# A change to a kernel

A Trainium2 kernel in raw Bass. Each change is traced through the code before it is run; then its result is given, and at the end why.

## The inputs

From the reference program:

~~~python
kernel_name = 'mk_gnn_ffn_d2_gnn_r8_1ed52c'
~~~

The reference program's inputs, by name, type and shape:

~~~text
x: float32 [6250, 256]
src: int32 [106250]
dst: int32 [106250]
edge_weight: float32 [106250]
L0_gnn_W6: float32 [256, 256]
L0_gnn_b6: float32 [256]
L0_gnn_W7: float32 [256, 256]
L0_gnn_b7: float32 [256]
L0_gnn_Wp: float32 [256, 256]
L0_gnn_bp: float32 [256]
L0_ffn_Wr: float32 [256, 8]
L0_ffn_br: float32 [8]
L0_ffn_W1: float32 [8, 256, 512]
L0_ffn_b1: float32 [8, 512]
L0_ffn_W2: float32 [8, 512, 256]
L0_ffn_b2: float32 [8, 256]
L0_ffn_gamma: float32 [256]
L0_ffn_beta: float32 [256]
L1_gnn_W1: float32 [256, 256]
L1_gnn_b1: float32 [256]
L1_gnn_W2: float32 [256, 256]
L1_gnn_b2: float32 [256]
L1_ffn_gate_w: float32 [256, 8]
L1_ffn_gate_b: float32 [8]
L1_ffn_w1: float32 [8, 256, 1024]
L1_ffn_b1: float32 [8, 1024]
L1_ffn_w2: float32 [8, 1024, 256]
L1_ffn_b2: float32 [8, 256]
~~~

## The kernel

This version passes the check below. Parts that the changes do not touch are left out, as marked.

~~~python
import concourse.bass as bass
from concourse import mybir
from contextlib import ExitStack
N = 6250
D = 256
NE = 106250
P = 128
NT = -(-N // P)
NP = NT * P
LAST = N - (NT - 1) * P
U = 7
VR = 4
RL = 4 * U
GROUPS = ((0, 2), (2, 4), (4, 5), (5, 6), (6, 7))
NI = NT // U
KC = D // P
ROW1 = D + 4
Q = 4
RS_ = 8
# ... lines 20 to 23 left out
NC = -(-(-(-NE // P)) // 16) * 16
NGR = NC // Q
AHEAD = 4
# ... lines 27 to 34 left out
FIRST, LAP = 6, 12
assert FIRST + LAP * NI + 4 + U <= NBT
NG = -(-NE // (P * P)) * P // Q
BK = 4
# ... lines 39 to 51 left out
DONE = [max(0, ((g - 7) * 242) >> 10) for g in range(NGR)]
READY = [min([g for g in range(NGR) if DONE[g] > t], default=NGR) for t in range(NT)]
TAIL = min(t for t in range(NT) if READY[t] + AHEAD >= NGR)
EARLY = {READY[t] + AHEAD: t for t in range(TAIL)}
# ... lines 56 to 59 left out
    def __init__(self, sem, base=0):
        self.sem, self.base, self.k, self.i, self.per = sem, base, 0, None, 0
# ... lines 62 to 76 left out
def gnn_ffn(nc, x, src, dst, edge_weight, W6, b6, W7, b7, Wp, bp, Wr, br, W1a, b1a, W2a, b2a, gamma, beta,
            G1, g1, G2, g2, gate_w, gate_b, w1, b1, w2, b2, out):
    f32, i32, u32, i16, bf16 = (mybir.dt.float32, mybir.dt.int32, mybir.dt.uint32, mybir.dt.int16, mybir.dt.bfloat16)
    ALU, ACT, AX, ENG = mybir.AluOpType, mybir.ActivationFunctionType, mybir.AxisListType, mybir.EngineType
# ... lines 81 to 87 left out
    tab4 = nc.dram_tensor("tab4", [NP, D], f32).ap()
# ... lines 89 to 94 left out
    with ctx:
        def sb(name, shape, dt=f32):
            return ctx.enter_context(nc.sbuf_tensor(name, shape, dt))
        def sem(name):
            return ctx.enter_context(nc.semaphore(name))
        X = sb("X", [P, NT * D])
        ACC = sb("ACC", [P, (NT + 1) * D])
        WORK = sb("WORK", [P, 14912])
        SRC = sb("SRC", [P, EC], i32)
        DST = sb("DST", [P, EC])
        EW = sb("EW", [P, EC])
        NRM = sb("NRM", [P, EC])
        XIN = sb("XIN", [P, U * D])
        XT = sb("XT", [P, U * D])
        WA = sb("WA", [P, KC * D])
        WBC = sb("WBC", [P, 2 * KC * D])
        BA = sb("BA", [P, D])
# ... lines 112 to 116 left out
        ONE = sb("ONE", [P, P])
# ... lines 118 to 126 left out
        RS = sb("RS", [P, NT])
        SD = sb("SD", [P, NT])
        DINV = sb("DINV", [P, NT])
# ... lines 130 to 133 left out
        SSQ = sb("SSQ", [P, NT])
        NRV = sb("NRV", [P, NT])
# ... lines 136 to 138 left out
        DIX = sb("DIX", [P, Q])
        DRX = sb("DRX", [P, Q])
        PRD = sb("PRD", [P, 4 * Q])
        DRT = sb("DRT", [P, 4 * Q])
        DRI = sb("DRI", [P, 4 * Q])
# ... lines 144 to 149 left out
        ZERO = sb("ZERO", [P, 1])
# ... lines 151 to 163 left out
        PS = [PSA[:, b * 512:(b + 1) * 512] for b in range(8)]
# ... lines 165 to 206 left out
        TU = WORK[:, 2 * U * D:3 * U * D]
        H7T = [WORK[:, 5376 + k * KC * GT:5376 + (k + 1) * KC * GT] for k in range(2)]
        HID = [XIN, XT]
        RUN, RSM = [XIN[:, k * D:(k + 1) * D] for k in range(2)], XIN[:, 2 * D:2 * D + NT]
        RSL, NEG = XIN[:, 3 * D:3 * D + 1], XIN[:, 3 * D + 1:3 * D + 2]
        SFT = [WORK[:, 8960 + k * KC * GT:8960 + (k + 1) * KC * GT] for k in range(2)]
        FT = [WORK[:, 8960 + k * D:8960 + (k + 1) * D] for k in range(BK)]
# ... lines 214 to 219 stand in the diff
        XG = [WORK[:, RS_ * Q * ROW1 + k * D:RS_ * Q * ROW1 + (k + 1) * D] for k in range(2)]
        W1S = WORK[:, 0:2 * KC * F0]
        W2S = WORK[:, 2048:2048 + 2 * FC0 * D]
        XT0 = WORK[:, 4096:4096 + KC * GT]
        H0 = WORK[:, 5888:5888 + 2 * FC0 * GT]
        B2P = ACC[:, 0:2 * D]
# ... lines 226 to 251 left out
        s_x, s_e, s_w, s_par = sem("x_loaded"), sem("edges_loaded"), sem("weights_loaded"), sem("parameters_loaded")
# ... lines 253 to 263 left out
        s_dost, s_accz, s_zf = sem("degree_column_stored"), sem("sums_cleared"), sem("slots_cleared")
# ... lines 265 to 268 left out
        s_mm, s_od, s_stg = sem("product_ready"), sem("product_taken"), sem("tile_stored")
        s_st = [sem(f"stores_of_batch_{k}") for k in range(2)]
        s_put = sem("tile_staged")
        s_free, s_tick = sem("groups_summed"), sem("ticks")
        s_row = [sem(f"rows_gathered_{q}") for q in range(RS_)]
        s_rx = [sem(f"first_rows_gathered_{q}") for q in range(PX)]
        s_sel, s_mx = sem("selection_ready"), sem("selection_more")
        s_p, s_pe = sem("sums_ready"), sem("sums_more")
        s_vx, s_sums = sem("further_window_steps"), sem("layer_summed")
        s_ri, s_rr = sem("wide_group_indices"), sem("wide_group_rows")
        s_rp, s_rs = sem("wide_group_products"), sem("wide_group_roots")
        s_span = sem("windows_ready")
        s_prd, s_dr = sem("degree_products_ready"), sem("degree_roots_ready")
        s_nm, s_scl = sem("norms_ready"), sem("selection_scaled")
        s_u2, s_rd = sem("second_product"), sem("rows_redone")
# ... lines 284 to 297 stand in the diff
        s_b1 = sem("second_biases_loaded")
        s_nid = sem("numbers_ready")
# ... lines 300 to 308 left out
        s_dv = sem("vector_steps")
        dve = Count(s_dv)
        block = ctx.enter_context(nc.Block())
        TAB1, TAB2, TAB3, TAB4 = range(4)
# ... lines 313 to 326 left out
        def wait_rows(engine, layer, g):
            if in_x(layer, g):
                engine.wait_ge(s_rx[slot_of(layer, g)], 16 * Q * (g // ROUND + 1))
            else:
                engine.wait_ge(s_row[slot_of(layer, g)], 16 * Q * (turn_of(layer, g) // RS_ + 1))
# ... lines 332 to 337 left out
        def window_count(engine, g):
            return nc.values_load_multi_w_load_instructions(
                EXTRA[0:1, bass.ds(g, 1)], engines=(engine,), min_val=0, max_val=NP // W,
                skip_runtime_bounds_check_because="a count of windows of nodes")[1][0]
# ... lines 342 to 344 left out
        def sums(t):
            return ACC[:, t * D:(t + 1) * D]
        def turned(n):
            return 2 if n == 1 else BK
        def early_f(t):
# ... lines 350 to 359 stand in the diff
            return PS[t % BK][:, 0:D]
        def slot_6(t):
# ... lines 362 to 368 left out
        def counts_of(v, j):
            first, end = GROUPS[j]
# ... lines 371 to 381 left out
        def load_edges(engine, into, edges):
            nb, blk = NE // (P * P), P * P
            rr, tail = (NE - nb * blk) // P, NE % P
# ... lines 385 to 391 left out
        def _(sp):
# ... lines 393 to 401 left out
            def store_table(k, tab):
                for i in range(NI):
                    b = i % 2
                    for u in range(U):
                        t = U * i + u
                        sp.wait_ge(s_put, NT * k + t + 1)
                        sp.dma_start(tab[t * P:(t + 1) * P, 0:D], sums(t) if k >= TAB3 else stage(t)).then_inc(s_st[b], 16)
                    if i:
                        sp.wait_ge(s_st[1 - b], stores_before(k, 1 - b) + 16 * U * ((i - 1) // 2 + 1))
                        sp.sem_inc(s_stg, U)
                sp.wait_ge(s_st[0], stores_before(k, 0) + 16 * U * 4)
                sp.sem_inc(s_stg, U)
            def tile_landed(k, t):
                sp.wait_ge(s_st[t % 2], stores_before(k, t % 2) + 16 * (t // 2 + 1))
                sp.sem_inc(s_stg, 1)
            def store_tiles(k, tab):
                for t in range(NT):
                    if 2 <= t <= TAIL:
                        tile_landed(k, t - 2)
# ... lines 421 to 427 stand in the diff
                    sp.wait_ge(s_st[b], stores_before(k + 1, b))
                sp.sem_inc(s_stg, NT - TAIL)
            redone = sp.alloc_register("redone_rows")
            sp.reg_mov(redone, 1)
            def store_redone(tab):
                with sp.If(window_count(ENG.SP, NG + 1) > 0):
                    with sp.Fori(0, NT) as t:
                        sp.wait_ge(s_rd, sp.snap(redone))
                        sp.sem_inc(s_tick, 1)
                        sp.dma_start(tab[ts(t, P), 0:D], REDO_Y).then_inc(s_rs, 16)
                        sp.reg_add(redone, redone, 1)
                    sp.nop()
            sp.wait_ge(s_metad, 32)
            sp.dma_start(META.rearrange("p (r c) -> p r c", r=2),
                         meta_d.rearrange("(a r) c -> a r c", a=1).to_broadcast([P, 2, EC])).then_inc(s_metal, 16)
            sp.dma_start(WA[:, :].rearrange("p (k d) -> p k d", k=KC),
                         W6.rearrange("(k p) d -> p k d", p=P)).then_inc(s_w, 16)
            for sb_t, dr in ((BA, b6), (BC, bp), (GAM, gamma), (BET, beta)):
                sp.dma_start(sb_t[:, :], dr.rearrange("(a d) -> a d", a=1).to_broadcast([P, D])).then_inc(s_par, 16)
            sp.dma_start(GBS[:, :], gate_b.rearrange("(a d) -> a d", a=1).to_broadcast([P, E1])).then_inc(s_par, 16)
# ... lines 448 to 458 left out
            for k in range(CLEAR):
                sp.dma_start(slots_x[k * 16 * P:(k + 1) * 16 * P, :].rearrange("(t p) d -> p t d", p=P),
                             FILL[:, :].rearrange("p (a d) -> p a d", a=1).to_broadcast([P, 16, ROW1])).then_inc(s_zf, 16)
# ... lines 462 to 468 left out
            sp.dma_start(DIB[:, 0:NP], degrees_d[0:1, :].to_broadcast([P, NP])).then_inc(s_dibd, 16)
            with nc.allow_non_contiguous_dma(reason="6272 elements, once"):
                sp.dma_start(CNT[:, :], degrees_d[1:2, :].rearrange("a (t p) -> p (a t)", p=P)).then_inc(s_cld, 16)
            def load_rows_again():
                sp.wait_ge(s_free, 4 + 2 * ROUND)
# ... lines 474 to 477 left out
            sp.wait_ge(s_sums, 1)
            for sb_t, dr in ((WB, W7), (WC, Wp)):
                sp.dma_start(sb_t.rearrange("p (k d) -> p k d", k=KC),
                             dr.rearrange("(k p) d -> p k d", p=P)).then_inc(s_w, 16)
# ... lines 482 to 485 left out
            for k, e in enumerate(chosen):
                sp.dma_start(W1S[:, k * KC * F0:(k + 1) * KC * F0].rearrange("p (k f) -> p k f", k=KC),
                             W1a[bass.ds(e, 1), :, :].rearrange("e (k p) f -> p (e k) f", p=P)).then_inc(s_fw, 16)
                with nc.allow_non_contiguous_dma(reason="512 elements, once"):
                    sp.dma_start(B1S[:, k * FC0:(k + 1) * FC0],
                                 b1a[bass.ds(e, 1), :].rearrange("e (f p) -> p (e f)", p=P)).then_inc(s_fw, 16)
            for k, e in enumerate(chosen):
                sp.dma_start(W2S[:, k * FC0 * D:(k + 1) * FC0 * D].rearrange("p (k f) -> p k f", k=FC0),
                             W2a[bass.ds(e, 1), :, :].rearrange("e (k p) f -> p (e k) f", p=P)).then_inc(s_fl, 16)
# ... lines 495 to 505 stand in the diff
                             w1[e].rearrange("(k p) f -> p k f", p=P)).then_inc(s_lw[k], 16)
                sp.dma_start(W2L[:, k * FC1 * D:(k + 1) * FC1 * D].rearrange("p (k f) -> p k f", k=FC1),
                             w2[e].rearrange("(k p) f -> p k f", p=P)).then_inc(s_lw[k], 16)
                sp.dma_start(B2L[k][:, :], b2[e:e + 1, :].to_broadcast([P, D])).then_inc(s_lw[k], 16)
            for i in range(NI):
# ... lines 511 to 517 left out
            sp.wait_ge(s_tt, 4 * NT)
            load_expert(0)
            for k in range(RL // U):
                sp.wait_ge(s_sct[k], 16 * U * len(range(k, NI, RL // U)))
# ... lines 522 to 533 left out
        def _(po):
# ... lines 535 to 569 left out
            def hold(semaphore, value):
                po.wait_ge(semaphore, value)
                po.sem_inc(s_tick, 1)
            turn = po.alloc_register("wide_turn")
# ... lines 574 to 587 left out
            def table_stored(k):
                po.wait_ge(s_stg, NT * (k + 1))
            po.memset(EWO[:, :], 1.0).then_inc(s_ewo, 1)
            po.memset(DEGROW, 0.0).then_inc(s_accz, 1)
# ... lines 592 to 606 left out
            table_stored(TAB2)
            po.wait_ge(s_sums, 1)
            gather_edges(1, tab2, D)
            gather_wide(tab2, D)
            table_stored(TAB3)
# ... lines 612 to 617 stand in the diff
            gather_wide(tab4, D)
            po.wait_ge(s_zf, 16 * CLEAR)
# ... lines 620 to 630 left out
            po.wait_ge(s_by, 16 * NI)
            po.wait_ge(s_out, 16 * (NI + 1))
# ... lines 633 to 651 left out
        def _(pe):
# ... lines 653 to 701 left out
            pe.wait_ge(s_w, 16)
            more, turn = pe.alloc_register("more_windows"), pe.alloc_register("wide_rows")
# ... lines 704 to 720 left out
            def gate_node(n):
                if n < NT + KC:
                    pe.wait_ge(s_lc, n + 1)
                for c in range(KC):
                    last = pe.matmul(slot_g(n), XG[n % 2][:, c * P:(c + 1) * P] if n < NT + KC else ONE[:, :],
                                     GWS[:, c * EM:(c + 1) * EM], start=(c == 0), stop=(c == KC - 1))
                last.then_inc(s_gate, 1)
            def gate_step(g):
                n, turn = divmod(g, 3)
                if turn == 1 and n < NT + KC:
# ... lines 731 to 755 stand in the diff
                        last = pe.transpose(PS[0][:, c * P:(c + 1) * P], REDO[:, c * P:(c + 1) * P], IDN[:, :])
# ... lines 757 to 763 stand in the diff
                    wait_rows(pe, layer, g)
                    if layer == 0:
                        pe.wait_ge(s_scl, g + 1)
                    else:
                        pe.wait_ge(s_sel, NGR * (layer - 1) + g + 1)
# ... lines 769 to 784 stand in the diff
                            pe.wait_ge(s_rr, pe.snap(turn))
                            pe.nop()
                            pe.reg_add(turn, turn, 16 * Q)
                            with pe.Fori(0, extra):
                                pe.wait_ge(s_mx, pe.snap(more))
# ... lines 790 to 797 stand in the diff
                if t >= turned(n):
                    pe.wait_ge(s_ft, NT * n + t - turned(n) + 1)
# ... lines 800 to 818 stand in the diff
            pe.wait_ge(s_put, NT * (TAB2 + 1))
            sum_edges(1)
            def third_up(i):
                pe.wait_ge(s_ft, NT + U * (i + 1))
# ... lines 823 to 843 left out
            pe.wait_ge(s_w, 48)
# ... lines 845 to 905 left out
            pe.matmul(PS[7][:, 0:2], ONE[0:1, :], SM[0:1, 120:122], start=True, stop=True).then_inc(s_wabp, 1)
            pe.wait_ge(s_fw, 64)
            for i in range(NI):
                up_products(i)
                if not i:
# ... lines 911 to 920 stand in the diff
                if j:
                    pe.wait_ge(s_pos, j)
                pe.wait_ge(s_oh, j + 1)
                pe.matmul(gate_of(j)[:, 256:256 + b - a], TRI[:, :], counts_of(OH, j), start=True, stop=False)
                pe.matmul(gate_of(j)[:, 256:256 + b - a], ONE[:, :], counts_of(CUM, j), start=False, stop=True)\
# ... lines 926 to 929 left out
            for t in range(NT):
                if t + BK - 1 < NT:
                    turn_sums(t + BK - 1, 3)
                pe.wait_ge(s_ft, NT * 3 + t + 1)
# ... lines 934 to 990 left out
        def _(ac):
# ... lines 992 to 1004 left out
            def normalise_first(t):
                if t >= 2 * U and t % U == 0:
                    ac.wait_ge(s_stg, t - U)
                ac.activation(stage(t), X[:, t * D:(t + 1) * D], ACT.Identity, bias=NMR[:, t:t + 1],
                              scale=RS[:, t:t + 1]).then_inc(s_put, 1)
            ac.activation(SM[0:1, 126:127], EPSL[0:1, :], ACT.Sqrt)
            for b in range(NBT):
# ... lines 1012 to 1014 left out
                for j in range(HB - PB):
                    k, c = b % 2 * HB + j, HB * b + j
                    last = ac.activation(LOWW[:, k * LOW:(k + 1) * LOW], LO[:, k * LOW:(k + 1) * LOW], ACT.Copy,
                                         scale=EW[:, c:c + 1])
# ... lines 1019 to 1031 left out
            def roots(g):
                h = slice(Q * (g % 4), Q * (g % 4 + 1))
                ac.wait_ge(s_prd, g + 1)
                ac.activation(DRT[:, h], PRD[:, h], ACT.Sqrt, bias=EPSD[:, :]).then_inc(s_dr, 1)
            def scale_selection(g):
                ac.wait_ge(s_nm, g + 1)
                for j in range(Q):
                    part = SEL[g % NS][:, j * P:(j + 1) * P]
                    last = ac.activation(part, part, ACT.Copy, scale=NRM[:, Q * g + j:Q * g + j + 1])
                last.then_inc(s_scl, 1)
# ... lines 1042 to 1057 stand in the diff
                scale_selection(g)
            for g in range(NGR):
                if g + 3 < NGR:
                    roots(g + 3)
# ... lines 1062 to 1073 stand in the diff
            ac.reg_mov(turn, 1)
            with ac.If(window_count(ENG.Activation, NG) > 0):
                with ac.Fori(0, NGR) as g:
                    with ac.If(window_count(ENG.Activation, g) > 0):
                        ac.wait_ge(s_rp, ac.snap(turn))
                        ac.activation(DRT[:, 0:Q], PRD[:, 0:Q], ACT.Sqrt, bias=EPSD[:, :]).then_inc(s_rs, 1)
# ... lines 1080 to 1089 stand in the diff
            def copy_batch(i):
                if i >= 2:
                    ac.wait_ge(s_u3, 4 * (i - 1))
                for u in range(U):
                    copy_turned(by_block(SFT[i % 2])[:, :, u * P:(u + 1) * P], U * i + u, 1)
            for i in range(2):
                copy_batch(i)
            for n in range(4 * NI):
# ... lines 1098 to 1101 left out
                ac.activation(H7T[i % 2][:, fo * GT + hf * (GT // 2):fo * GT + (hf + 1) * (GT // 2)],
                              PS[n % 3][:, 0:GT // 2], ACT.Relu, bias=B7C[:, fo:fo + 1]).then_inc(s_h7, 1)
# ... lines 1104 to 1127 left out
            def deviation_of_tiles(n, u0, u1):
                ac.wait_ge(s_v7, n)
                ac.activation(NR7[:, u0:u1].rearrange("p (u a) -> p u a", a=1),
                              MV7[:, 2 * u0:2 * u1].rearrange("p (u c) -> p u c", c=2)[:, :, 1:2],
                              ACT.Sqrt, bias=EPSL[:, :]).then_inc(s_d7, 1)
# ... lines 1133 to 1135 left out
            for i in range(1, NI):
                copy_rows(i)
                deviation_of_tiles(i, 0, U)
                gelus(i)
                deviation_of_batch(i - 1, 2)
# ... lines 1141 to 1170 stand in the diff
                copy_turned(by_block(FT[t % BK]), t, 3)
            def square(t):
                ac.wait_ge(s_a6, t + 1)
                if t >= 2:
                    ac.wait_ge(s_vb, NI * 3 + t - 1)
                ac.activation(SQD[t % 2], X[:, t * D:(t + 1) * D], ACT.Square, bias=LG[:, t * EM + E1:(t + 1) * EM],
                              accum_out=SSQ[:, t:t + 1]).then_inc(s_vb, 1)
                if t % U == U - 1:
                    i = t // U
                    ac.wait_ge(s_vb, NI * 3 + t + 1)
                    ac.activation(SD[:, U * i:U * (i + 1)], SSQ[:, U * i:U * (i + 1)], ACT.Sqrt, bias=EPSL[:, :],
                                  scale=1.0 / D).then_inc(s_sb, 1)
            def normalise(t):
# ... lines 1184 to 1188 left out
                ac.activation(RING[t % RL][:, 0:D], X[:, t * D:(t + 1) * D], ACT.Identity, bias=NMR[:, t:t + 1],
                              scale=RS[:, t:t + 1]).then_inc(s_nrm, 1)
# ... lines 1191 to 1194 left out
            for n in range(NT + KC):
# ... lines 1196 to 1198 left out
                ac.activation(XG[n % 2], slot_n(n), ACT.Copy).then_inc(s_lc, 1)
            ac.wait_ge(s_gate, NT + KC + 1)
            ac.activation(LG, PS[6][:, 0:NT * EM], ACT.Copy).then_inc(s_lc, 1)
            for c in range(KC):
                ac.activation(WG[:, c * DG + D:(c + 1) * DG], slot_g(NT + c), ACT.Copy).then_inc(s_lc, 1)
# ... lines 1204 to 1241 left out
        def _(ve):
            def settle():
                ve.wait_ge(s_dv, dve.now())
            def hold(semaphore, value):
                ve.wait_ge(semaphore, value)
                ve.sem_inc(s_tick, 1)
            step = dve.tell
            def slot(v, u):
                return v[:, u * D:(u + 1) * D]
# ... lines 1251 to 1316 left out
            for b in range(NBT):
# ... lines 1318 to 1333 left out
                i, turn = divmod(b - FIRST - LAP - 2, LAP)
# ... lines 1335 to 1360 left out
            z, zd, zx, zr, zw = (register(name, value) for name, value in (
# ... lines 1362 to 1422 left out
            def chained(ins):
                ins.then_inc(s_vx, 1)
                ve.reg_add(zx, zx, 1)
# ... lines 1426 to 1432 stand in the diff
                    hold(s_pe, ve.snap(z))
                    ve.reg_add(z, z, 1)
                    chained(ve.tensor_copy(REDO_T, PS[0][:, 0:D]))
# ... lines 1436 to 1451 stand in the diff
                            base = a_node(first_node(g))
                            chained(ve.tensor_copy(IDX[:, :], edges(SRC, g)))
                            ve.sem_inc(s_ri, 1)
                            if not layer:
                                wide_norms(g, base, extra)
                            chained(ve.tensor_copy(DRX[:, :], edges(DST, g)))
# ... lines 1458 to 1462 left out
                            with ve.Fori(0, extra) as e:
# ... lines 1464 to 1467 left out
                                ve.sem_inc(s_mx, 1)
                                hold(s_pe, ve.snap(z))
                                ve.reg_add(z, z, 1)
                                ve.reg_add(zu, zu, D)
                                chained(add_half(0, True, a_tile(ve.snap(zl))))
                                chained(add_half(0, False, a_tile(ve.snap(zu))))
                                ve.reg_mov(zx_next, zl)
# ... lines 1475 to 1482 stand in the diff
                d = DIE[:, 0:Q]
                chained(select(SELD, edges(REL, g)))
                chained(degrees_of(DEGS, SELD, base))
                chained(sum_of(d, DEGS))
                chained(ve.tensor_copy(DRX[:, :], edges(REL, g)))
# ... lines 1488 to 1496 left out
                ve.sem_inc(s_rp, 1)
# ... lines 1498 to 1509 left out
            def weigh(g):
                ve.tensor_tensor(edges(NRM, g), quad(DRI, g), edges(EW, g), ALU.mult).then_inc(s_nm, 1)
            def sum_weighted():
# ... lines 1513 to 1530 left out
                for g in range(NGR):
# ... lines 1532 to 1554 left out
                    ve.sem_inc(s_free, 1)
# ... lines 1556 to 1559 left out
            def look_for_late_groups():
# ... lines 1561 to 1569 left out
                step(ve.tensor_reduce(LATE[:, 0:1], BOUND, AX.X, ALU.max))
                settle()
                step(ve.tensor_scalar(LATE[:, 0:1], LATE[:, 0:1], 0.0, None, ALU.is_gt))
                settle()
                step(ve.tensor_tensor(LATE[:, 0:1], LATE[:, 0:1], LATE[:, 1:2], ALU.max))
# ... lines 1575 to 1581 stand in the diff
                            c = Q * g + j
                            last = ve.tensor_scalar(SEL[g % NS][:, j * P:(j + 1) * P], PLACES, DST[:, c:c + 1],
                                                    NRM[:, c:c + 1], ALU.is_equal, ALU.mult)
                        last.then_inc(s_sel, 1)
                    else:
                        place(SEL[g % NS], edges(DST, g)).then_inc(s_sel, 1)
                number_places()
                for g in range(AHEAD):
                    load_spots(g)
# ... lines 1591 to 1598 stand in the diff
                        load_spots(g + AHEAD)
# ... lines 1600 to 1605 stand in the diff
                    SDG[:, b % 12 * HB * W:(b % 12 + 1) * HB * W].rearrange("p (j n) -> p j n", n=W),
                    PLACES[:, 0:W].rearrange("p (a n) -> p a n", a=1).to_broadcast([P, HB, W]),
                    by_edge(REL[:, HB * b:HB * (b + 1)]).to_broadcast([P, HB, W]), ALU.is_equal)
            def add_degrees(sums, first):
                nodes = DEGROW[:, bass.ds(first, W)]
                return ve.tensor_tensor(nodes, nodes, sums, ALU.add)
            def wide_degrees():
                with ve.If(window_count(ENG.DVE, NG) > 0):
                    with ve.Fori(0, NGR) as g:
                        extra = window_count(ENG.DVE, g)
                        with ve.If(extra > 0):
# ... lines 1617 to 1619 left out
                            with ve.Fori(0, extra) as e:
                                chained(ve.tensor_scalar(DRX[:, :], DRX[:, :], float(W), None, ALU.subtract))
                                chained(select(SDG[:, 0:Q * W], DRX[:, :]))
                                ve.sem_inc(s_dmx, 1)
# ... lines 1624 to 1628 left out
            ve.wait_ge(s_accz, 1)
            for b in range(RS_):
                degree_selection(b).then_inc(s_sd, 1)
            for g in range(NGR):
                k, n = divmod(g, RS_)
                load_window(g)
                if not n:
                    ve.wait_ge(s_dp, g + RS_)
# ... lines 1637 to 1686 left out
            def add_to_mean(t):
                scale = RSL if t == NT - 1 else RS[:, t:t + 1]
# ... lines 1689 to 1839 left out
            def stage_third(i):
                tk = slice(U * i, U * (i + 1))
                ve.wait_ge(s_sb, 2 * NI + i + 1)
# ... lines 1843 to 1846 left out
                for t in range(U * i, U * (i + 1)):
                    ve.tensor_scalar(sums(t), X[:, t * D:(t + 1) * D], MV[:, 2 * t:2 * t + 1], RSD[:, t:t + 1],
                                     ALU.subtract, ALU.mult).then_inc(s_put, 1)
# ... lines 1850 to 1857 left out
            stage_third(NI - 2)
            take(NI - 1, 0, BK)
            step(finish(NI - 1, NI, 0, BK))
# ... lines 1861 to 1867 stand in the diff
            settle()
            def begin_node(t):
# ... lines 1870 to 1908 stand in the diff
                step(ve.tensor_copy(NID, NIDI.bitcast(i32)))
                step(ve.tensor_copy(E8, E8I.bitcast(i32)))
# ... lines 1911 to 2084 left out
~~~

## The check

Each version is built for the chip and then run in the instruction-level simulator with its race detector on. The run must end, and the outputs must be finite and agree with the reference within bounds. A version can fail by a data race, a semaphore race, a deadlock, NaN or inf, wrong values, a read of memory that it has not written, or a refusal by the build. The simulator fills memory that was never written with NaN and refuses most reads of bytes that still belong to an earlier tile.

## Change 1, to the kernel above

~~~diff
--- before.py
+++ after.py
@@ -214,6 +214,9 @@
         FT0 = [XT[:, 2 * Q * P + k * D:2 * Q * P + (k + 1) * D] for k in range(2)]
         STAGED = [XIN[:, 3 * Q * P:3 * Q * P + D], BB[:, :], SEL[4][:, 0:D]]
         REDO, REDO_T, REDO_Y = FT0[0], FT0[1], STAGED[0]
+        SCALED = [WORK[:, 9984 + k * D:9984 + (k + 1) * D] for k in range(3)]
+        HIDDEN = [WORK[:, 10752 + k * D:10752 + (k + 1) * D] for k in range(3)]
+        SQUARES = WORK[:, 11520:11520 + D]
         BOUND = WORK[0:1, RS_ * Q * ROW1 + NPW:RS_ * Q * ROW1 + NPW + NGR]
         LATE = WORK[0:1, RS_ * Q * ROW1 + NPW + NGR:RS_ * Q * ROW1 + NPW + NGR + 2]
         assert RS_ * Q * ROW1 + NPW + NGR + 2 <= 14912
@@ -284,14 +287,14 @@
         s_u3, s_h7, s_d3, s_a3 = sem("third_up"), sem("third_hidden"), sem("third_product"), sem("third_added")
         s_xn, s_xb = sem("node_sums_begun"), sem("node_sums_biased")
         s_u5, s_a5, s_u6, s_a6 = sem("fifth_product"), sem("fifth_taken"), sem("sixth_product"), sem("sixth_added")
-        s_nrv = sem("length_scales_ready")
+        s_nrv, s_own = sem("length_scales_ready"), sem("own_rows_loaded")
         s_tt, s_ft = sem("sums_transposed"), sem("transposed_sums_copied")
         s_mean, s_rl, s_e1, s_x1 = sem("mean_ready"), sem("route_logits"), sem("exp_input"), sem("exp_done")
         s_ex, s_wab, s_wabp = sem("experts_chosen"), sem("expert_weights_row"), sem("expert_weights_spread")
         s_fw, s_fl, s_fws = sem("first_weights_loaded"), sem("further_weights_loaded"), sem("chosen_experts_scaled")
         s_up, s_hid = sem("up_product"), sem("hidden_ready")
         s_v7, s_d7 = sem("variances_of_7"), sem("deviations_of_7")
-        s_w2, s_sq, s_nr = sem("second_weights_loaded"), sem("squares_ready"), sem("lengths_ready")
+        s_sq, s_nr = sem("squares_ready"), sem("lengths_ready")
         s_gate, s_pos = sem("rows_times_gate"), sem("positions_read")
         s_n6 = sem("last_scales")
         s_nrm, s_lt, s_lc = sem("rows_normalised"), sem("old_rows_transposed"), sem("old_rows_copied")
@@ -350,10 +353,12 @@
             return PS[4 if t <= TAIL else t - TAIL - 1][:, 0:D]
         def early_p(t):
             return PS[5 if t <= TAIL else t - TAIL + 1][:, 0:D]
-        def staged(t):
-            return STAGED[t % 2 if t < TAIL + 2 else 2]
+        def staged(k, t):
+            return (SCALED if k == TAB4 else STAGED)[t % 2 if t < TAIL + 2 else 2]
+        def early_ft(layer, t):
+            return (FT if layer else FT0)[t % 2]
         def stores_before(k, b):
-            return 16 * sum(((NT + 1 - b) // 2 if j == TAB2 else U * (4, 3)[b]) for j in range(k))
+            return 16 * sum(((NT + 1 - b) // 2 if j in (TAB2, TAB4) else U * (4, 3)[b]) for j in range(k))
         def slot_f(t, n):
             return PS[8 - turned(n) + t % turned(n)][:, 0:D]
         def slot_p(t):
@@ -421,7 +426,7 @@
                     if t == TAIL:
                         tile_landed(k, t - 1)
                     sp.wait_ge(s_put, NT * k + t + 1)
-                    sp.dma_start(tab[t * P:(t + 1) * P, 0:D], staged(t)).then_inc(s_st[t % 2], 16)
+                    sp.dma_start(tab[t * P:(t + 1) * P, 0:D], staged(k, t)).then_inc(s_st[t % 2], 16)
                     if k == TAB2 and READY[t] <= 2 * ROUND < READY[min(t + 1, NT - 1)]:
                         load_rows_again()
                 for b in range(2):
@@ -495,11 +500,19 @@
                 sp.dma_start(B2P[:, k * D:(k + 1) * D], b2a[bass.ds(e, 1), :].to_broadcast([P, D])).then_inc(s_fl, 16)
             for sb_t, dr in ((WA[:, :], G1), (WG, G2)):
                 sp.dma_start(sb_t.rearrange("p (k d) -> p k d", k=KC)[:, :, 0:D],
-                             dr.rearrange("(k p) d -> p k d", p=P)).then_inc(s_w2, 16)
+                             dr.rearrange("(k p) d -> p k d", p=P)).then_inc(s_w, 16)
             for sb_t, dr in ((BA, g1), (BB, g2)):
-                sp.dma_start(sb_t[:, :], dr.rearrange("(a d) -> a d", a=1).to_broadcast([P, D])).then_inc(s_w2, 16)
+                sp.dma_start(sb_t[:, :], dr.rearrange("(a d) -> a d", a=1).to_broadcast([P, D])).then_inc(s_w, 16)
             store_table(TAB3, tab3)
-            store_table(TAB4, tab4)
+            store_tiles(TAB4, tab4)
+            store_redone(tab4)
+            sp.wait_ge(s_sums, 3)
+            for t in range(NT):
+                if t:
+                    sp.wait_ge(s_own, 16 * t)
+                if t >= BK:
+                    sp.wait_ge(s_free, 4 + 3 * NGR + t - BK + RS_ + 2)
+                sp.dma_start(FT[t % BK], tab4[t * P:(t + 1) * P, :]).then_inc(s_own, 16)
             def load_expert(e):
                 k = e % 2
                 sp.dma_start(W1L[:, k * KC * F1:(k + 1) * KC * F1].rearrange("p (k f) -> p k f", k=KC),
@@ -612,6 +625,7 @@
             gather_edges(2, tab3, D)
             gather_wide(tab3, D)
             table_stored(TAB4)
+            po.wait_ge(s_sums, 3)
             po.iota(NIDI.bitcast(i32), pattern=[[P, NT]], base=0, channel_multiplier=1).then_inc(s_nid, 1)
             po.iota(E8I.bitcast(i32), pattern=[[0, NT], [1, E1]], base=0, channel_multiplier=0).then_inc(s_nid, 1)
             gather_edges(3, tab4, D)
@@ -731,25 +745,29 @@
                     turn_node(n)
                 if turn == 2 and 2 <= n < NT + KC + 3:
                     gate_node(n - 2)
-            def early_turn(t):
-                pe.wait_ge(s_free, 4 + READY[t])
+            def early_turn(layer, t):
+                pe.wait_ge(s_free, 4 + NGR * layer + READY[t])
                 if 0 < t <= TAIL:
-                    pe.wait_ge(s_ft, t)
+                    pe.wait_ge(s_ft, NT * layer + t)
                 for c in range(KC):
                     last = pe.transpose(early_f(t)[:, c * P:(c + 1) * P], sums(t)[:, c * P:(c + 1) * P], IDN[:, :])
                 last.then_inc(s_tt, 1)
-            def second_product(into, turned_rows):
-                pe.matmul(into, ONE[0:1, :], BA[0:1, :], start=True, stop=False)
+            def tile_product(layer, into, turned_rows):
+                if not layer:
+                    pe.matmul(into, ONE[0:1, :], BA[0:1, :], start=True, stop=False)
                 for c in range(KC):
                     last = pe.matmul(into, turned_rows[:, c * P:(c + 1) * P], WA[:, c * D:(c + 1) * D],
-                                     start=False, stop=(c == KC - 1))
+                                     start=(layer > 0 and c == 0), stop=(c == KC - 1))
                 return last
-            def early_product(t):
-                pe.wait_ge(s_ft, t + 1)
+            def early_product(layer, t):
+                pe.wait_ge(s_ft, NT * layer + t + 1)
                 if 0 < t <= TAIL:
-                    pe.wait_ge(s_put, NT * TAB2 + t)
-                second_product(early_p(t), FT0[t % 2]).then_inc(s_u2, 1)
-            def redo_second():
+                    if layer:
+                        pe.wait_ge(s_a5, t)
+                    else:
+                        pe.wait_ge(s_put, NT * TAB2 + t)
+                tile_product(layer, early_p(t), early_ft(layer, t)).then_inc(s_u5 if layer else s_u2, 1)
+            def redo_products(layer):
                 with pe.Fori(0, NT):
                     pe.wait_ge(s_mx, pe.snap(more))
                     for c in range(KC):
@@ -757,7 +775,7 @@
                     last.then_inc(s_pe, 1)
                     pe.reg_add(more, more, 1)
                     pe.wait_ge(s_mx, pe.snap(more))
-                    second_product(PS[1][:, 0:D], REDO_T).then_inc(s_pe, 1)
+                    tile_product(layer, PS[1][:, 0:D], REDO_T).then_inc(s_pe, 1)
                     pe.reg_add(more, more, 1)
             def sum_edges(layer):
                 for g in range(NGR):
@@ -769,16 +787,16 @@
                     product(SEL[g % NS], rows_of(layer, g), g % 4).then_inc(s_p, 1)
                     if layer == 3:
                         gate_step(g)
-                    if layer == 0 and g in EARLY:
-                        early_turn(EARLY[g])
-                    if layer == 0 and g - 1 in EARLY:
-                        early_product(EARLY[g - 1])
-                if layer == 0:
+                    if layer in (0, 2) and g in EARLY:
+                        early_turn(layer, EARLY[g])
+                    if layer in (0, 2) and g - 1 in EARLY:
+                        early_product(layer, EARLY[g - 1])
+                if layer in (0, 2):
                     for t in range(TAIL, NT):
-                        early_turn(t)
+                        early_turn(layer, t)
                     for t in range(TAIL, NT):
-                        early_product(t)
-                with pe.If(window_count(ENG.PE, NG + (layer == 0)) > 0):
+                        early_product(layer, t)
+                with pe.If(window_count(ENG.PE, NG + (layer in (0, 2))) > 0):
                     with pe.Fori(0, NGR) as g:
                         extra = window_count(ENG.PE, g)
                         with pe.If(extra > 0):
@@ -790,8 +808,8 @@
                                 product(SELX, ROWS[0:Q], 0).then_inc(s_pe, 1)
                                 pe.reg_add(more, more, 1)
                         pe.nop()
-                    if layer == 0:
-                        redo_second()
+                    if layer in (0, 2):
+                        redo_products(layer)
                     pe.nop()
                 pe.wait_ge(s_sums, layer + 1)
             def turn_sums(t, n):
@@ -800,19 +818,6 @@
                 for c in range(KC):
                     last = pe.transpose(slot_f(t, n)[:, c * P:(c + 1) * P], sums(t)[:, c * P:(c + 1) * P], IDN[:, :])
                 last.then_inc(s_tt, 1)
-            def tile_products(w, used, taken, n):
-                for t in range(BK - 1):
-                    turn_sums(t, n)
-                for t in range(NT):
-                    if t + BK - 1 < NT:
-                        turn_sums(t + BK - 1, n)
-                    pe.wait_ge(s_ft, NT * n + t + 1)
-                    if t >= BK:
-                        pe.wait_ge(taken, t - BK + 1)
-                    for c in range(KC):
-                        last = pe.matmul(slot_p(t), FT[t % BK][:, c * P:(c + 1) * P], w[:, c * D:(c + 1) * D],
-                                         start=(c == 0), stop=(c == KC - 1))
-                    last.then_inc(used, 1)
             pe.wait_ge(s_span, 1)
             pe.wait_ge(s_par, 144)
             sum_edges(0)
@@ -911,10 +916,9 @@
                     pe.wait_ge(s_fws, 1)
                 down_products(i)
             pe.wait_ge(s_od, NT)
+            pe.wait_ge(s_w, 112)
             sum_edges(2)
-            pe.wait_ge(s_w2, 64)
-            tile_products(WA, s_u5, s_a5, 2)
-            pe.wait_ge(s_a5, NT)
+            pe.wait_ge(s_put, NT * (TAB4 + 1))
             sum_edges(3)
             def positions(j):
                 a, b = 0, E1 * (U * (GROUPS[j][1] - GROUPS[j][0]) + 1)
@@ -1042,16 +1046,16 @@
             def copy_turned(into, t, n):
                 ac.wait_ge(s_tt, NT * n + t + 1)
                 ac.activation(into, by_block(slot_f(t, n)), ACT.Copy).then_inc(s_ft, 1)
-            def copy_early(t):
-                ac.wait_ge(s_tt, t + 1)
+            def copy_early(layer, t):
+                ac.wait_ge(s_tt, NT * layer + t + 1)
                 if t >= 2:
-                    ac.wait_ge(s_u2, t - 1)
-                ac.activation(FT0[t % 2], early_f(t), ACT.Copy).then_inc(s_ft, 1)
+                    ac.wait_ge(s_u5 if layer else s_u2, t - 1)
+                ac.activation(early_ft(layer, t), early_f(t), ACT.Copy).then_inc(s_ft, 1)
             def rectify(t):
                 ac.wait_ge(s_u2, t + 1)
                 if 2 <= t < TAIL + 2:
                     ac.wait_ge(s_stg, NT * TAB2 + t - 1)
-                ac.activation(staged(t), early_p(t), ACT.Relu).then_inc(s_put, 1)
+                ac.activation(staged(TAB2, t), early_p(t), ACT.Relu).then_inc(s_put, 1)
             for g in range(3):
                 roots(g)
             for g in range(2):
@@ -1062,12 +1066,12 @@
                 if g + 2 < NGR:
                     scale_selection(g + 2)
                 if g in EARLY:
-                    copy_early(EARLY[g])
+                    copy_early(0, EARLY[g])
                 if g - 2 in EARLY:
                     rectify(EARLY[g - 2])
             rectify(TAIL - 1)
             for t in range(TAIL, NT):
-                copy_early(t)
+                copy_early(0, t)
             for t in range(TAIL, NT):
                 rectify(t)
             turn = ac.alloc_register("wide_turn")
@@ -1080,10 +1084,12 @@
                         ac.reg_add(turn, turn, 1)
                     ac.nop()
                 ac.nop()
+            def clear_sums():
+                for first, end in ((0, U), (U, NT + 1)):
+                    ac.activation(ACC[:, first * D:end * D], ZERO[:, :].to_broadcast([P, (end - first) * D]), ACT.Copy)\
+                        .then_inc(s_accz, 1)
             ac.wait_ge(s_sums, 1)
-            for first, end in ((0, U), (U, NT + 1)):
-                ac.activation(ACC[:, first * D:end * D], ZERO[:, :].to_broadcast([P, (end - first) * D]), ACT.Copy)\
-                    .then_inc(s_accz, 1)
+            clear_sums()
             ac.wait_ge(s_cnt, 1)
             ac.activation(DINV[:, :], CNT[:, :], ACT.Sqrt).then_inc(s_root, 1)
             ac.wait_ge(s_par, 144)
@@ -1141,30 +1147,47 @@
             deviation_of_tiles(NI, 0, BK)
             deviation_of_tiles(NI + 1, BK, U)
             deviation_of_batch(NI - 1, 2)
-            for t in range(NT):
+            def shift_node(t):
                 ac.wait_ge(s_xn, t + 1)
                 x_t = X[:, t * D:(t + 1) * D]
                 ac.activation(x_t, x_t, ACT.Identity, bias=NMR[:, t:t + 1]).then_inc(s_xb, 1)
-            def square(t):
-                i, u = divmod(t, U)
+            def length(t):
                 ac.wait_ge(s_a5, t + 1)
-                ac.activation(TU[:, u * D:(u + 1) * D], HID[i % 2][:, u * D:(u + 1) * D], ACT.Square,
-                              accum_out=SSQ[:, t:t + 1]).then_inc(s_sq, 1)
-                if u == U - 1:
-                    ac.wait_ge(s_sq, t + 1)
-                    ac.activation(NRV[:, U * i:U * (i + 1)], SSQ[:, U * i:U * (i + 1)], ACT.Sqrt).then_inc(s_nr, 1)
+                ac.activation(SQUARES, HIDDEN[t % 3], ACT.Square, accum_out=SSQ[:, t:t + 1]).then_inc(s_sq, 1)
+                ac.wait_ge(s_sq, t + 1)
+                ac.activation(NRV[:, t:t + 1], SSQ[:, t:t + 1], ACT.Sqrt).then_inc(s_nr, 1)
             def stage_scaled(t):
-                i, u = divmod(t, U)
-                if not u:
-                    ac.wait_ge(s_nrv, i + 1)
-                ac.activation(sums(t), HID[i % 2][:, u * D:(u + 1) * D], ACT.Copy, scale=NRV[:, t:t + 1])\
-                    .then_inc(s_put, 1)
-            for t in range(NT):
-                square(t)
-                if t >= U + 2:
-                    stage_scaled(t - U - 2)
-            for t in range(NT - U - 2, NT):
+                ac.wait_ge(s_nrv, t + 1)
+                if 2 <= t < TAIL + 2:
+                    ac.wait_ge(s_stg, NT * TAB4 + t - 1)
+                ac.activation(staged(TAB4, t), HIDDEN[t % 3], ACT.Copy, scale=NRV[:, t:t + 1]).then_inc(s_put, 1)
+            for g in range(NGR):
+                if g < NT:
+                    shift_node(g)
+                if g in EARLY:
+                    copy_early(2, EARLY[g])
+                if g - 2 in EARLY:
+                    length(EARLY[g - 2])
+                if g - 3 in EARLY:
+                    stage_scaled(EARLY[g - 3])
+            copy_early(2, TAIL)
+            length(TAIL - 1)
+            for t in range(TAIL + 1, NT):
+                copy_early(2, t)
+            stage_scaled(TAIL - 1)
+            length(TAIL)
+            for t in range(TAIL, NT):
+                if t + 1 < NT:
+                    length(t + 1)
                 stage_scaled(t)
+            with ac.If(window_count(ENG.Activation, NG + 1) > 0):
+                with ac.Fori(0, NT):
+                    ac.wait_ge(s_rp, ac.snap(turn))
+                    ac.activation(DRT[:, 0:1], PRD[:, 0:1], ACT.Sqrt).then_inc(s_rs, 1)
+                    ac.reg_add(turn, turn, 1)
+                ac.nop()
+            ac.wait_ge(s_sums, 3)
+            clear_sums()
             def copy_last(t):
                 if t >= BK:
                     ac.wait_ge(s_u6, t - BK + 1)
@@ -1426,7 +1449,7 @@
                 hold(s_vx, ve.snap(zx))
             def window_of(g):
                 return firsts[g // RS_][g % RS_]
-            def redo_second():
+            def redo_products(layer):
                 with ve.Fori(0, NT) as t:
                     chained(ve.tensor_copy(REDO, ACC[:, ts(t, D)]))
                     ve.sem_inc(s_mx, 1)
@@ -1436,16 +1459,31 @@
                     ve.sem_inc(s_mx, 1)
                     hold(s_pe, ve.snap(z))
                     ve.reg_add(z, z, 1)
-                    chained(ve.tensor_scalar(REDO_Y, PS[1][:, 0:D], 0.0, None, ALU.max))
+                    if layer:
+                        redo_lengths(t)
+                    else:
+                        chained(ve.tensor_scalar(REDO_Y, PS[1][:, 0:D], 0.0, None, ALU.max))
                     ve.sem_inc(s_rd, 1)
                     ve.reg_add(zr, zr, 15)
                     hold(s_rs, ve.snap(zr))
                     ve.reg_add(zr, zr, 1)
+            def redo_lengths(t):
+                chained(ve.tensor_copy(DIX[:, 0:1], DINV[:, bass.ds(t, 1)]))
+                chained(ve.scalar_tensor_tensor(REDO_Y, PS[1][:, 0:D], DIX[:, 0:1], BA[:, :], ALU.mult, ALU.add))
+                chained(ve.tensor_tensor(REDO_T, REDO_Y, REDO_Y, ALU.mult))
+                chained(ve.tensor_reduce(PRD[:, 0:1], REDO_T, AX.X, ALU.add))
+                ve.sem_inc(s_rp, 1)
+                hold(s_rs, ve.snap(zr))
+                ve.reg_add(zr, zr, 1)
+                chained(ve.tensor_scalar(DRI[:, 0:1], DRT[:, 0:1], 1e-12, None, ALU.max))
+                chained(ve.reciprocal(DRI[:, 0:1], DRI[:, 0:1]))
+                chained(ve.tensor_tensor(DRI[:, 0:1], DRI[:, 0:1], DIX[:, 0:1], ALU.mult))
+                chained(ve.tensor_scalar(REDO_Y, REDO_Y, DRI[:, 0:1], None, ALU.mult))
             def wide_groups(layer):
-                with ve.If(window_count(ENG.DVE, NG + (layer == 0)) > 0):
-                    if layer == 0:
-                        ve.wait_ge(s_put, NT * (TAB2 + 1))
-                        ve.wait_ge(s_stg, NT * (TAB2 + 1))
+                with ve.If(window_count(ENG.DVE, NG + (layer in (0, 2))) > 0):
+                    if layer in (0, 2):
+                        ve.wait_ge(s_put, NT * (TAB4 + 1 if layer else TAB2 + 1))
+                        ve.wait_ge(s_stg, NT * (TAB4 + 1 if layer else TAB2 + 1))
                     with ve.Fori(0, NGR) as g:
                         extra = window_count(ENG.DVE, g)
                         with ve.If(extra > 0):
@@ -1475,8 +1513,8 @@
                                 ve.reg_mov(zl, zu)
                                 ve.reg_mov(zu, zx_next)
                         ve.nop()
-                    if layer == 0:
-                        redo_second()
+                    if layer in (0, 2):
+                        redo_products(layer)
                     ve.nop()
                 ve.sem_inc(s_sums, 1)
             def wide_norms(g, base, extra):
@@ -1575,7 +1613,7 @@
                 settle()
                 step(ve.tensor_copy(EXTRA[:, NG + 1:NG + 2], LATE[:, 0:1]))
                 settle()
-            def sum_edges(layer, between):
+            def sum_edges(layer, between, tail=None):
                 def choose(g):
                     if layer == 1:
                         for j in range(Q):
@@ -1591,8 +1629,8 @@
                     choose(g)
                 for g in range(NGR):
                     spot = spots_of(g)
-                    if layer == 1 and not g:
-                        ve.wait_ge(s_accz, 3)
+                    if layer != 2 and not g:
+                        ve.wait_ge(s_accz, 3 if layer == 1 else 5)
                     ve.wait_ge(s_p, NGR * layer + g + 1)
                     add_sums(g % 4, spot).then_inc(s_free, 1)
                     if g + AHEAD < NGR:
@@ -1600,6 +1638,8 @@
                         choose(g + AHEAD)
                     between(g)
                     ve.wait_ge(s_free, 4 + NGR * layer + g + 1)
+                if tail:
+                    tail()
                 wide_groups(layer)
             def degree_selection(b):
                 return ve.tensor_tensor(
@@ -1861,7 +1901,7 @@
             take(NI - 1, BK, U)
             finish(NI - 1, NI + 1, BK, U).then_inc(s_vb, 1)
             stage_third(NI - 1)
-            ve.wait_ge(s_w2, 64)
+            ve.wait_ge(s_w, 112)
             step(ve.tensor_scalar(OPR[:, :], RS[:, :], 1.0, None, ALU.add))
             step(ve.scalar_tensor_tensor(NMR[:, :].rearrange("p (t a) -> p t a", a=1), means, -1.0,
                                          RS[:, :].rearrange("p (t a) -> p t a", a=1), ALU.mult, ALU.mult))
@@ -1870,39 +1910,41 @@
                 if t < NT:
                     x_t = X[:, t * D:(t + 1) * D]
                     ve.scalar_tensor_tensor(x_t, x_t, OPR[:, t:t + 1], BB[:, :], ALU.mult, ALU.add).then_inc(s_xn, 1)
+            def hidden(t):
+                ve.wait_ge(s_u5, t + 1)
+                if t >= 3:
+                    ve.wait_ge(s_put, NT * TAB4 + t - 2)
+                ve.scalar_tensor_tensor(HIDDEN[t % 3], early_p(t), DINV[:, t:t + 1], BA[:, :],
+                                        ALU.mult, ALU.add).then_inc(s_a5, 1)
+            def length_scale(t):
+                ve.wait_ge(s_nr, t + 1)
+                nr = NRV[:, t:t + 1]
+                step(ve.tensor_scalar(nr, nr, 1e-12, None, ALU.max))
+                settle()
+                step(ve.reciprocal(nr, nr))
+                settle()
+                ve.tensor_tensor(nr, nr, DINV[:, t:t + 1], ALU.mult).then_inc(s_nrv, 1)
+            def node_and_lengths(g):
+                begin_node(g)
+                if g - 2 in EARLY:
+                    hidden(EARLY[g - 2])
+                if g - 3 in EARLY:
+                    length_scale(EARLY[g - 3])
+            def last_lengths():
+                for t in range(TAIL - 1, NT):
+                    hidden(t)
+                    if t >= TAIL:
+                        length_scale(t - 1)
+                length_scale(NT - 1)
             ve.wait_ge(s_put, NT * (TAB3 + 1))
-            sum_edges(2, begin_node)
-            def copy_turned(t):
-                ve.wait_ge(s_tt, 2 * NT + t + 1)
-                if t >= BK:
-                    ve.wait_ge(s_u5, t - BK + 1)
-                ve.tensor_copy(FT[t % BK], slot_f(t, 2)).then_inc(s_ft, 1)
-            def hidden(t):
-                i, u = t // U, t % U
-                if i >= 2:
-                    ve.wait_ge(s_put, NT * TAB4 + t - 2 * U + 1)
-                ve.wait_ge(s_u5, t + 1)
-                ve.scalar_tensor_tensor(slot(HID[i % 2], u), slot_p(t), DINV[:, t:t + 1], BA[:, :],
-                                        ALU.mult, ALU.add).then_inc(s_a5, 1)
-            def length_scales(i):
-                ve.wait_ge(s_nr, i + 1)
-                nr = NRV[:, U * i:U * (i + 1)]
-                step(ve.tensor_scalar(nr, nr, 1e-12, None, ALU.max))
-                settle()
-                step(ve.reciprocal(nr, nr))
-                settle()
-                ve.tensor_tensor(nr, nr, DINV[:, U * i:U * (i + 1)], ALU.mult).then_inc(s_nrv, 1)
-            for m in range(NT + BK - 1):
-                if m < NT:
-                    copy_turned(m)
-                t = m - BK + 1
-                if t >= 0:
-                    hidden(t)
-                    if t % U == 1 and t > U:
-                        length_scales(t // U - 1)
-            length_scales(NI - 1)
-            ve.wait_ge(s_put, NT * (TAB4 + 1))
+            sum_edges(2, node_and_lengths, last_lengths)
             def prepare_gating(g):
+                if RS_ <= g < RS_ + NT:
+                    t = g - RS_
+                    ve.wait_ge(s_own, 16 * (t + 1))
+                    ve.wait_ge(s_free, 4 + 3 * NGR + g + 1)
+                    step(ve.tensor_tensor(sums(t), sums(t), FT[t % BK], ALU.add))
+                    settle()
                 if g != RS_:
                     return
                 ve.wait_ge(s_nid, 2)
~~~

### Trace

1. The hunks, in order.
 - Views: SCALED at WORK 9984..10752, HIDDEN at 10752..11520, SQUARES at 11520..11776.
 - Semaphores: s_own is added; s_w2 goes and its loads join s_w.
 - Helpers: staged(k, t), early_ft, and stores_before with TAB4 counted by tile.
 - SP: store_tiles(TAB4), store_redone(tab4), then an own-row reload from tab4 into FT.
 - Pool: waits s_sums 3 before the iotas.
 - PE: early_turn, early_product and redo also run in layer 2; tile_products goes; there are waits on s_w 112 and on full s_put.
 - ScalarE: copy_early(2), length, stage_scaled, a redo root loop, and a second clear_sums.
 - VectorE: redo_lengths, an accz wait for layers other than 2, a tail hook, new hidden and length_scale, and own-row adds in prepare_gating.

2. Constants. NT=49, and NE/P rounds up to 832 columns, so NGR=208. READY[t] = 7+ceil((t+1)·1024/242): READY[0]=12, READY[44]=198, READY[45]=202, READY[46]=206, READY[47]=READY[48]=208. TAIL is the first t with READY+4 ≥ 208, so 46. EARLY keys run from 16 (t=0) to 206 (t=45), at least 4 apart.

3. Could `if layer != 2 and not g: wait s_accz 3 if layer == 1 else 5` hang in layer 0? This sum_edges waits for PE, whose s_sel target is NGR*(layer-1)+..., and layer 0 goes by s_nm/s_scl and sum_weighted, so it serves layers 1 to 3. The increments are 1 (Pool memset), 2 (first clear) and 2 (second clear), total 5. The second clear comes after s_sums 3 and does not wait for layer 3. No hang.

4. Main loop of layer 2, with e the key of tile t. PE at e: early_turn waits s_free 4+416+READY[t] and s_ft 98+t, then writes PS[4]. ScalarE at e copies into FT[t%2] after s_u5 ≥ t-1, so product t-2 is done. PE at e+1: product into PS[5] after s_a5 ≥ t, so VectorE has read the old value. VectorE at e+2: hidden waits s_u5 t+1. ScalarE at e+2: length. VectorE at e+3: length_scale. ScalarE at e+3: stage_scaled. For t=0 that is 16, 17, 18, 19. Each of these VectorE waits in iteration g depends on PE work before product g. ScalarE shift_node(g) waits on begin_node(g), which is called first in node_and_lengths(g). There is no cycle. A middle trip, t=44 (e=202): hidden at 204, scale at 205, next copy at 206.

5. The tail. VectorE runs hidden 45, hidden 46, scale 45, hidden 47, scale 46, hidden 48, scale 47, scale 48. ScalarE runs copy 46, length 45, copies 47 and 48, stage 45, length 46, length 47, stage 46, length 48, stage 47, stage 48. PE product 45 precedes the turns. Copy 48 needs s_u5 47, which is product 46, which needs s_a5 46 (hidden 45): available. Hidden 48 needs s_put 147+46, so stage 45, which needs scale 45 and no later scale. Length 47 needs hidden 47, issued before scale 46. The order closes without a cycle.

6. PSUM banks in the tail: turns 47 and 48 use PS[0] and PS[1], products 47 and 48 use PS[2] and PS[3]. The turns wait s_free 4+624, so all group products have been read. The layer 3 products return to banks 0 to 3 only after `pe.wait_ge(s_put, NT * (TAB4 + 1))`, which implies every hidden read.

7. Rings. HIDDEN[t%3]: s_put 147+t-2 means tile t-3 is staged. SCALED[t%2]: s_stg 147+t-1 means tile t-2 landed. At t=47 that is 46 stores, and SP gives landed(44) and landed(45) at t=46. Tile 48 takes slot 2, fresh. SQUARES is rewritten only after the s_sq wait. s_stg sums to 46+3=49 for the table, and s_st adds 25 and 24 stores, as stores_before says.

8. Does the new space overlap live WORK? H0 starts at 5888 and may reach over it, as may SFT. The H0 readers are down_products, earlier on PE than the turns that lead to FT, HIDDEN and SCALED writes. Rows end at 8320 and XG at 8832, disjoint. BOUND and LATE belong to the layer 0 search; the later flag is in EXTRA.

9. Values. WA is G1 after s_w 112: 16+32+64=112, which agrees with the passing waits 16 and 48. Can a G load satisfy the 48? The printed PE order puts that wait before the expert-selection work, on which `chosen` depends; the lines that read `chosen` are left out. With no bias matmul the group starts at c == 0. hidden multiplies by DINV and adds BA, as before. BB now holds g2 and would be destroyed by STAGED[1], but TAB4 uses SCALED.

10. Layer 3 formerly began from scaled rows in ACC. Now ACC is cleared and tab4 rows are added. SP reads tab4 after s_sums 3, after its own full s_st waits and the redo stores. At g=8+t VectorE waits s_own 16(t+1) and s_free 628+g+1, adds, and settles. SP refills the slot for tile t after s_free 628+t-4+8+2, the group summed after the settled add of t-4. For t=4 that is 638, group 9 summed, while tile 0 was added at g=8. The last, t=48, is at g=56, well inside 208. s_own has one load in flight at a time. Tiles are turned for n=3 only after s_sums 4, and copy_last overwrites FT after that.

11. clear_sums against ACC readers: PE's turns were seen by ScalarE through s_tt, and VectorE's adds and redo precede the s_sums increment. The first layer 3 add waits accz 5. Column NT is cleared too.

12. Redo branch. ScalarE continues `turn` from layer 0, and VectorE's zr goes +1 for the root and +16 for the store, matching s_rs. SP's `redone` goes on from NT+1 if layer 0 ran it; both use EXTRA[NG+1]. REDO_T is rewritten only after hold(s_pe). Root buffers DRT and PRD are handed over by s_rp and s_rs. All engines test the same flag. VectorE waits s_put and s_stg for TAB4 first, and neither depends on it.

13. Operand rules: hidden reads one PSUM tensor (PS[5]) and writes SBUF; ScalarE reads PS[4] and SBUF. The Trainium skill's page "PSUM — Partial Sum Buffer" allows at most one PSUM tensor input for a VectorE instruction and separates engines by bank, and both hold here. Where NIDI and E8I lie is left out; the iotas now follow s_sums 3, which covers redo scratch, but their disjointness from FT cannot be checked.

14. Weighing. No printed line gives a fault. The riskiest new access is the own-row DMA into FT beside the VectorE add; `sp.wait_ge(s_free, 4 + 3 * NGR + t - BK + RS_ + 2)` with the settle closes it. What remains is unseen aliasing in layer 3. The forecast is that the version passes.

Verdict before the run: it passes the check (chance of passing: 77 in 100).

### Result

The version passed the check. It also gave the right result on a Trainium2 chip.

## Why change 1 passed

A near version failed with a data race:

~~~text
RaceCondition: Single-core race (core 0)
READ(ACC) without proper synchronization with prior op WRITE(ACC) which is DVE instruction #5501, but this READ is only synchronized with DVE instructions through #5499.
Prior Instruction I-51513 : DVE TensorTensor out=[dt.float32@ACC_set:R[DVE_tmp_51516][[12800, 64], [1, 256]]] in=[dt.float32@ACC_set:R[DVE_tmp_51516][[12800, 64], [1, 256]], dt.float32@PSA_set+1024:[[4096, 64], [1, 256]]] op=AluOpType.add  update:S[groups_summed]++1
[cut]
~~~

From that version to this one:

~~~diff
--- before.py
+++ after.py
@@ -1943,4 +1943,5 @@
                     t = g - RS_
                     ve.wait_ge(s_own, 16 * (t + 1))
+                    ve.wait_ge(s_free, 4 + 3 * NGR + g + 1)
                     step(ve.tensor_tensor(sums(t), sums(t), FT[t % BK], ALU.add))
                     settle()
~~~

The easiest place to break was the own-row add inside `between(g)`. In `sum_edges`, VectorE issues `add_sums(g % 4, spot).then_inc(s_free, 1)`, then calls `between(g)`, and only afterwards reaches `ve.wait_ge(s_free, 4 + NGR * layer + g + 1)`. From g = 8 to 56, `prepare_gating` adds tile t = g - 8 to `sums(t)`, which is in the same ACC buffer, at a moment when the group's add may still be in flight.

`ve.wait_ge(s_free, 4 + 3 * NGR + g + 1)`, or 628 + g + 1, waits for exactly that add. `settle()` then completes the own-row add before the next group's add.

The near version lacks only that wait. Its message names the prior write as a VectorE `TensorTensor` add on ACC that updates `groups_summed`, #5501, while the read is ordered only through #5499. The reader is likely `ve.tensor_tensor(sums(t), sums(t), FT[t % BK], ALU.add)`. The PSA offset 1024 is PS[2], so g % 4 = 2.

The deciding rule is in the message and in the Trainium skill's Vector engine page: program order on VectorE does not make a read after a write safe, and a semaphore does. The near version on a chip: not run.

The trace in hindsight. The forecast was right. Step 10 carries the decision: it records that VectorE "waits s_own 16(t+1) and s_free 628+g+1", and its arithmetic for the FT refill holds (638 at t = 4, group 9 summed). It does not say that this s_free wait orders the own-row add behind the group's add to ACC, which is the hazard that the near version hit. Step 14 instead ranked the FT reload as riskiest. Recounting gives NGR 208, TAIL 46, READY[44] 198 and s_w 112, as stated. Steps 8, 9 and 13 rested partly on left-out lines (the extent of H0, the reads of `chosen`, where NIDI and E8I lie). The result shows no fault for this run; whether the redo branch of step 12 was taken is not shown.

To carry over. When new work is hooked in between a VectorE accumulate and the wait that normally follows it, check that a wait or an explicit drain orders the new instruction behind that accumulate if both touch the same bytes and one of them writes. Issue order on VectorE does not order the read after the write.
